# A change to a kernel

A Trainium2 kernel in raw Bass. Each change is traced through the code before it is run; then its result is given, and at the end why.

## The inputs

The reference program's inputs, by name, type and shape:

~~~text
x: float32 [64, 128, 256]
ctx_512: float32 [64, 128, 128]
fside_BxSxS_0: float32 [64, 128, 128]
L0_xattn_a_ln1_g: float32 [256]
L0_xattn_a_ln1_b: float32 [256]
L0_xattn_a_ln2_g: float32 [128]
L0_xattn_a_ln2_b: float32 [128]
L0_xattn_a_Wq: float32 [256, 256]
L0_xattn_a_bq: float32 [256]
L0_xattn_a_Wk: float32 [128, 256]
L0_xattn_a_bk: float32 [256]
L0_xattn_a_Wv: float32 [128, 256]
L0_xattn_a_bv: float32 [256]
L0_xattn_a_Wo: float32 [256, 256]
L0_xattn_a_bo: float32 [256]
L0_xattn_v_ln1_g: float32 [256]
L0_xattn_v_ln1_b: float32 [256]
L0_xattn_v_ln2_g: float32 [128]
L0_xattn_v_ln2_b: float32 [128]
L0_xattn_v_Wq: float32 [256, 256]
L0_xattn_v_bq: float32 [256]
L0_xattn_v_Wk: float32 [128, 256]
L0_xattn_v_bk: float32 [256]
L0_xattn_v_Wv: float32 [128, 256]
L0_xattn_v_bv: float32 [256]
L0_xattn_v_Wo: float32 [256, 256]
L0_xattn_v_bo: float32 [256]
L0_xattn_ln_g: float32 [256]
L0_xattn_ln_b: float32 [256]
L0_xattn_fc_W: float32 [256, 256]
L0_xattn_fc_b: float32 [256]
~~~

## The kernel

This version passes the check below. Parts that the changes do not touch are left out, as marked.

~~~python
import concourse.bass as bass
from concourse import mybir
from contextlib import ExitStack
FP32 = mybir.dt.float32
F32R = mybir.dt.float32r
ALU = mybir.AluOpType
ACT = mybir.ActivationFunctionType
AX = mybir.AxisListType
EPS = 1e-5
P = 128
WARM_UP = 24
RING = 4
def xattn_kernel(nc, x, ctx_in, fside, w_q, w_kv, w_o, fc_w, vector_cols, bias_rows, out):
    B, S, DT = x.shape
    E = w_q.shape[2]
    KT = DT // P
    KE = E // P
    PAIRS = B // 2
    SCALE = float(E) ** -0.5
    NORMS, BIASES = 8, 12
    LN1, LN2, LNF = (0, 3), (2, 5), 6
    BO, BFC = (0, 1), 2
# ... lines 23 to 27 left out
    with es:
        def sb(name, shape, dt=FP32):
            return es.enter_context(nc.sbuf_tensor(name, shape, dt))
        def pb(name):
            return es.enter_context(nc.psum_tensor(name, [P, 512], FP32))
        def sem(name):
            return es.enter_context(nc.semaphore(name))
        ident = sb("ident", [P, P])
        mean_dt = sb("mean_dt", [P, P])
# ... lines 37 to 40 left out
        cols = sb("cols", [P, 2 * NORMS + BIASES])
        shift_less_gain = sb("shift_less_gain", [P, NORMS])
        bias_cols = cols[:, 2 * NORMS:2 * NORMS + BIASES]
        rows = sb("rows", [1, 3, E])
        wq = sb("wq", [P, 2, KT, E])
        wkv = sb("wkv", [P, 2, 2, E])
        wo = sb("wo", [P, 2, KE, DT])
        wf = sb("wf", [P, KT, DT])
        gained_q = sb("gained_q", [P, 2, KT, E])
        gained_kv = sb("gained_kv", [P, 2, 2, E])
        row_sum = sb("row_sum", [P, BIASES])
        added_row = sb("added_row", [P, BIASES])
        scaled_f = sb("scaled_f", [P, KT, DT])
        f2 = sb("f2", [P, KT, DT])
        q2T = sb("q2T", [P, 2, KE, DT])
        k2T = sb("k2T", [P, 2, KE, P])
        v2T = sb("v2T", [P, 2, KE, P])
        m_hi = sb("m_hi", [P, 2, KT, P], F32R)
        m_lo = sb("m_lo", [P, 2, KT, P], F32R)
# ... lines 60 to 95 left out
        result = sb("result", [P, 2, 2, DT])
        bank_xT, bank_cT, bank_s, bank_pT = pb("bank_xT"), pb("bank_cT"), pb("bank_s"), pb("bank_pT")
        bank_ac, bank_u, bank_y, bank_f = pb("bank_ac"), pb("bank_u"), pb("bank_y"), pb("bank_f")
        ident_made, consts_made, half_made = sem("ident_made"), sem("consts_made"), sem("half_made")
        cols_in, rows_in = sem("cols_in"), sem("rows_in")
        wq_in, wkv_in, wo_in, wf_in = sem("wq_in"), sem("wkv_in"), sem("wo_in"), sem("wf_in")
        diff_made, q_gained, kv_gained = sem("diff_made"), sem("q_gained"), sem("kv_gained")
        sums_made, sums_biased, rows_made = sem("sums_made"), sem("sums_biased"), sem("rows_made")
        q_turned, k_turned, v_turned = sem("q_turned"), sem("k_turned"), sem("v_turned")
        q2T_made, k2T_made, v2T_made = sem("q2T_made"), sem("k2T_made"), sem("v2T_made")
        f_scaled, f_means_made, f_folded = sem("f_scaled"), sem("f_means_made"), sem("f_folded")
        m_made, o_made = sem("m_made"), sem("o_made")
        hi_made, lo_made = sem("hi_made"), sem("lo_made")
        loaded = [sem(f"loaded{s}") for s in range(RING)]
        stored = [sem(f"stored{s}") for s in range(2)]
# ... lines 111 to 127 left out
        def is_pair(p):
            return not isinstance(p, int) or 0 <= p < PAIRS
        def wait_pairs(eng, semaphore, count):
            if not isinstance(count, int) or count > 0:
                eng.wait_ge(semaphore, count)
        def run_periods(eng, period, behind, ahead, skip=0, before={}):
            first = behind + skip
            rounds = (PAIRS - ahead - first) // RING
            after = first + rounds * RING
            for t in range(-ahead, first):
                before.get(t, lambda: None)()
                period(t, t)
            with eng.Fori(first, after - RING + 1, RING) as base:
                for j in range(RING):
                    period(base + j, first + j)
            for t in range(after, PAIRS + behind):
                period(t, t)
        q_banks, bank_k, bank_v, bank_sums = (bank_xT, bank_pT), bank_cT, bank_s, (bank_ac, bank_y)
        bank_m, bank_o, bank_fm = bank_u, bank_y, bank_f
        QK = 4 * KE
        def row_at(i, a, e):
            return (2 * i + a) * KE + e
        block = es.enter_context(nc.Block())
        @block.sync
        def _(sp):
            sp.dma_start(cols[:, :], vector_cols).then_inc(cols_in, 16)
            sp.dma_start(wq[:, :, :, :], w_q.rearrange("a (k p) e -> p a k e", p=P)).then_inc(wq_in, 16)
            sp.dma_start(wkv[:, :, :, :], w_kv.rearrange("a i p e -> p a i e")).then_inc(wkv_in, 16)
            def load(p, s):
                wait_pairs(sp, cn_ready, p - RING + 1)
                arrived = loaded[s % RING]
                sp.dma_start(x_all[:, bass.ds(p, 1), :, :], x_pairs[bass.ds(p, 1)].rearrange("p s b d -> s p b d")).then_inc(arrived, 16)
                sp.dma_start(raw[:, s % RING, 0, :, :], c_pairs[bass.ds(p, 1)].rearrange("p s b d -> s (p b) d")).then_inc(arrived, 16)
                sp.dma_start(raw[:, s % RING, 1, :, :], f_pairs[bass.ds(p, 1)].rearrange("p s b d -> s (p b) d")).then_inc(arrived, 16)
            def period(t, s):
                if is_pair(t - 4):
                    sp.wait_ge(out_ready, t - 4 + 1)
                    sp.dma_start(out_pairs[bass.ds(t - 4, 1)].rearrange("p s b d -> s (p b) d"),
                                 result[:, s % 2, :, :]).then_inc(stored[s % 2], 16)
                if is_pair(t + 5):
                    load(t + 5, s + 5)
            def load_wo():
                sp.dma_start(wo[:, :, :, :], w_o.rearrange("a (k p) d -> p a k d", p=P)).then_inc(wo_in, 16)
            def load_wf():
                sp.dma_start(rows[:, :, :], bias_rows).then_inc(rows_in, 16)
                sp.dma_start(wf[:, :, :], fc_w.rearrange("(k p) d -> p k d", p=P)).then_inc(wf_in, 16)
            run_periods(sp, period, 4, 5, before={-3: load_wf, -2: load_wo})
            for s in range(2):
                sp.wait_ge(stored[s], 16 * (PAIRS // 2))
        @block.gpsimd
        def _(pool):
            pool.memset(ident[:, :], 0.0).then_inc(ident_made, 1)
            pool.memset(eps[:, :], EPS)
            pool.memset(one[:, :], 1.0)
            pool.memset(minus_half[:, :], -0.5).then_inc(half_made, 1)
            pool.wait_ge(ident_made, 1)
            pool.affine_select(out=ident[:, :], in_=ident[:, :], compare_op=ALU.not_equal, fill=1.0,
                               base=0, pattern=[[-1, P]], channel_multiplier=1).then_inc(ident_made, 1)
            def norm_scalars(p, mv, mv_done, var_eps, var_done, rstd, rstd_done, prod, prod_done, offset, ready):
                pool.wait_ge(mv_done, p + 1)
                rows = var_eps.shape[1]
                pool.tensor_tensor(var_eps, mv[:, :, 1], eps[:, 0:rows], ALU.add).then_inc(var_done, 1)
                pool.wait_ge(var_done, p + 1)
                pool.tensor_tensor(rstd, var_eps, minus_half[:, 0:rows], ALU.pow).then_inc(rstd_done, 1)
                pool.wait_ge(rstd_done, p + 1)
                pool.tensor_tensor(prod, mv[:, :, 0], rstd, ALU.mult).then_inc(prod_done, 1)
                pool.wait_ge(prod_done, p + 1)
                pool.tensor_tensor(offset, one[:, 0:rows], prod, ALU.subtract).then_inc(ready, 1)
            pool.wait_ge(half_made, 1)
            def period(t, s):
                if is_pair(t + 2):
                    p, w = t + 2, s % 2
                    wait_pairs(pool, xn_ready, p - 1)
                    norm_scalars(p, in_mv[:, w], in_mv_done, in_var_eps[:, w], in_var_done, in_rstd[:, w],
                                 in_rstd_done, in_mean_rstd[:, w], in_prod_done, in_offset[:, w], in_norm_ready)
                    pool.wait_ge(in_norm_ready, p + 1)
                    wait_pairs(pool, ac_done, p - 3)
                if is_pair(t - 2):
                    w = s % 2
                    norm_scalars(t - 2, y_mv[:, w], y_mv_done, y_var_eps[:, w], y_var_done, y_rstd[:, w],
                                 y_rstd_done, y_mean_rstd[:, w], y_prod_done, y_offset[:, w], y_norm_ready)
                if is_pair(t + 2):
                    w, r = s % 2, (s + 2) % RING
                    for a in range(2):
                        for b in range(2):
                            i = 2 + 2 * a + b
                            last = pool.tensor_scalar(cn[:, r, a, b, :], raw[:, r, a, b, :], in_rstd[:, w, i:i + 1],
                                                      in_offset[:, w, i:i + 1], ALU.mult, ALU.add)
                    last.then_inc(cn_ready, 1)
                if is_pair(t):
                    w = s % 2
                    pool.wait_ge(inv_ready, t + 1)
                    wait_pairs(pool, pT_done, t - 1)
                    pool.tensor_tensor(attn[:, w], exps[:, w], inv_sum[:, w].unsqueeze(2).to_broadcast([P, 4, P]),
                                       ALU.mult).then_inc(attn_ready, 1)
            run_periods(pool, period, 2, 2)
        @block.scalar
        def _(act):
            def make_q2T():
                act.wait_ge(rows_made, 1)
                for a in range(2):
                    act.wait_ge(q_turned, a + 1)
                    for e in range(KE):
                        act.activation(q2T[:, a, e, :], q_banks[a][:, e * DT:(e + 1) * DT], ACT.Identity,
                                       bias=added_row[:, row_at(0, a, e):row_at(0, a, e) + 1]).then_inc(q2T_made, 1)
            def make_v2T():
                act.wait_ge(rows_made, 2)
                act.wait_ge(v_turned, 1)
                for a in range(2):
                    for e in range(KE):
                        at = (a * KE + e) * P
                        act.activation(v2T[:, a, e, :], bank_v[:, at:at + P], ACT.Identity,
                                       bias=added_row[:, row_at(2, a, e):row_at(2, a, e) + 1]).then_inc(v2T_made, 1)
            def make_m_hi():
                act.wait_ge(m_made, 1)
                act.activation(flat(m_hi), bank_m[:, :], ACT.Copy, scale=SCALE).then_inc(hi_made, 1)
            def make_o_f_hi():
                act.wait_ge(o_made, 1)
                act.activation(flat(o_hi), bank_o[:, :], ACT.Copy).then_inc(hi_made, 1)
                act.wait_ge(f_folded, 1)
                act.activation(flat(f_hi), flat(f2), ACT.Copy).then_inc(hi_made, 1)
            def make_v2T_m_hi():
                make_v2T()
                make_m_hi()
            make_q2T()
            def period(t, s):
                w, v = s % 2, (s + 1) % 2
                if is_pair(t - 3):
                    act.wait_ge(yT_done, t - 3 + 1)
                    act.activation(flat(yT_hi[v]), bank_ac[:, :], ACT.Copy).then_inc(yhi_ready, 1)
                if is_pair(t + 1):
                    act.wait_ge(xT_done, t + 1 + 1)
                    wait_pairs(act, u_done, t + 1 - 1)
                    act.activation(flat(xT_hi[v]), bank_xT[:, :], ACT.Copy).then_inc(xhi_ready, 1)
                if is_pair(t - 1):
                    act.wait_ge(pT_done, t - 1 + 1)
                    wait_pairs(act, ac_done, t - 1 - 1)
                    act.activation(flat(attnT[:, v]), bank_pT[:, :], ACT.Copy).then_inc(attnT_ready, 1)
                if is_pair(t + 1):
                    act.wait_ge(cT_done, t + 1 + 1)
                    wait_pairs(act, s_done, t + 1 - 1)
                    act.activation(flat(cT[:, v]), bank_cT[:, :], ACT.Copy).then_inc(cT_ready, 1)
                if is_pair(t + 2):
                    act.wait_ge(in_norm_ready, t + 2 + 1)
                    wait_pairs(act, xT_done, t + 2 - 1)
                    for b in range(2):
                        last = act.activation(xn[:, w, b, :], x_all[:, bass.ds(t + 2, 1), b, :], ACT.Identity,
                                              bias=in_offset[:, w, b:b + 1], scale=in_rstd[:, w, b:b + 1])
                    last.then_inc(xn_ready, 1)
                if is_pair(t - 1):
                    act.wait_ge(ac_done, t - 1 + 1)
                    wait_pairs(act, y_done, t - 1 - 1)
                    act.activation(flat(acT_hi[v]), bank_ac[:, :], ACT.Copy).then_inc(achi_ready, 1)
                if is_pair(t):
                    act.wait_ge(max_ready, t + 1)
                    wait_pairs(act, attn_ready, t - 1)
                    for i in range(4):
                        last = act.activation(exps[:, w, i, :], bank_s[:, i * P:(i + 1) * P], ACT.Exp,
                                              bias=neg_max[:, w, i:i + 1], accum_out=exp_sum[:, w, i:i + 1])
                    last.then_inc(exp_ready, 1)
                if is_pair(t + 1):
                    act.wait_ge(u_done, t + 1 + 1)
                    wait_pairs(act, s_done, t + 1 - 1)
                    act.activation(flat(uT[:, v]), bank_u[:, :], ACT.Copy).then_inc(uT_ready, 1)
                if is_pair(t - 2):
                    act.wait_ge(y_norm_ready, t - 2 + 1)
                    for b in range(2):
                        last = act.activation(yn[:, w, b, :], y[:, (s - 2) % RING, b, :], ACT.Identity,
                                              bias=y_offset[:, w, b:b + 1], scale=y_rstd[:, w, b:b + 1])
                    last.then_inc(yn_ready, 1)
            run_periods(act, period, 3, 2, before={-1: make_v2T_m_hi, 1: make_o_f_hi})
        @block.vector
        def _(dve):
            dve.memset(mean_dt[:, :], 1.0 / DT)
            dve.memset(mean_dc[:, :], 1.0 / P).then_inc(consts_made, 1)
            dve.wait_ge(cols_in, 16)
            dve.tensor_tensor(shift_less_gain[:, :], cols[:, NORMS:2 * NORMS], cols[:, 0:NORMS],
                              ALU.subtract).then_inc(diff_made, 1)
            def added_rows(n, cs, parts):
                dve.wait_ge(sums_made, n)
                dve.tensor_tensor(row_sum[:, cs], bank_sums[n - 1][:, cs], bias_cols[:, cs], ALU.add).then_inc(sums_biased, 1)
                dve.wait_ge(sums_biased, n)
                for lo, hi, width in parts:
                    last = dve.tensor_scalar(added_row[:, lo:hi], row_sum[:, lo:hi], 1.0 / width, None, ALU.mult)
                last.then_inc(rows_made, 1)
            dve.wait_ge(wq_in, 16)
            for a in range(2):
                for k in range(KT):
                    last = dve.tensor_scalar(gained_q[:, a, k, :], wq[:, a, k, :],
                                             cols[:, LN1[a] + k:LN1[a] + k + 1], None, ALU.mult)
                last.then_inc(q_gained, 1)
            dve.wait_ge(wkv_in, 16)
            for a in range(2):
                last = dve.tensor_scalar(gained_kv[:, a], wkv[:, a], cols[:, LN2[a]:LN2[a] + 1], None, ALU.mult)
            last.then_inc(kv_gained, 1)
            def make_k2T():
                added_rows(1, slice(0, QK), ((0, QK // 2, DT), (QK // 2, QK, P)))
                dve.wait_ge(rows_made, 1)
                dve.wait_ge(k_turned, 1)
                for a in range(2):
                    for e in range(KE):
                        at = (a * KE + e) * P
                        last = dve.tensor_scalar(k2T[:, a, e, :], bank_k[:, at:at + P],
                                                 added_row[:, row_at(1, a, e):row_at(1, a, e) + 1], None, ALU.add)
                last.then_inc(k2T_made, 1)
                added_rows(2, slice(QK, BIASES), ((QK, BIASES, P),))
            def scale_f_make_m_lo():
                dve.wait_ge(wf_in, 16)
                for k in range(KT):
                    last = dve.tensor_scalar(scaled_f[:, k, :], wf[:, k, :],
                                             shift_less_gain[:, LNF + k:LNF + k + 1], None, ALU.mult)
                last.then_inc(f_scaled, 1)
                dve.wait_ge(hi_made, 1)
                dve.scalar_tensor_tensor(flat(m_lo), bank_m[:, :], SCALE, flat(m_hi).bitcast(FP32),
                                         ALU.mult, ALU.subtract).then_inc(lo_made, 1)
            def fold_f():
                dve.wait_ge(f_means_made, 1)
                for k in range(KT):
                    last = dve.scalar_tensor_tensor(f2[:, k, :], wf[:, k, :], cols[:, LNF + k:LNF + k + 1],
                                                    bank_fm[:, 0:DT], ALU.mult, ALU.add)
                last.then_inc(f_folded, 1)
            def make_o_f_lo():
                dve.wait_ge(hi_made, 2)
                dve.tensor_tensor(flat(o_lo), bank_o[:, :], flat(o_hi).bitcast(FP32), ALU.subtract).then_inc(lo_made, 1)
                dve.wait_ge(hi_made, 3)
                dve.tensor_tensor(flat(f_lo), flat(f2), flat(f_hi).bitcast(FP32), ALU.subtract).then_inc(lo_made, 1)
            def period(t, s):
                w, v, r = s % 2, (s + 1) % 2, s % RING
                if is_pair(t - 2):
                    dve.wait_ge(y_bn_done, t - 2 + 1)
                    wait_pairs(dve, y_norm_ready, t - 2 - 1)
                if is_pair(t - 4):
                    p = t - 4
                    dve.wait_ge(f_done, p + 1)
                    wait_pairs(dve, stored[w], 8 * (p - w))
                    dve.tensor_tensor(flat(result[:, w]), bank_f[:, :], flat(y[:, r]), ALU.add).then_inc(out_ready, 1)
                if is_pair(t - 2):
                    for b in range(2):
                        last = dve.bn_aggr(y_mv[:, w, b, :], y_bn[:, w, b, :])
                    last.then_inc(y_mv_done, 1)
                if is_pair(t - 3):
                    dve.wait_ge(yhi_ready, t - 3 + 1)
                    dve.tensor_tensor(flat(yT_lo[v]), bank_ac[:, :], flat(yT_hi[v]).bitcast(FP32),
                                      ALU.subtract).then_inc(ylo_ready, 1)
                if is_pair(t + 1):
                    dve.wait_ge(xhi_ready, t + 1 + 1)
                    dve.tensor_tensor(flat(xT_lo[v]), bank_xT[:, :], flat(xT_hi[v]).bitcast(FP32),
                                      ALU.subtract).then_inc(xlo_ready, 1)
                if is_pair(t):
                    dve.wait_ge(s_done, t + 1)
                    wait_pairs(dve, exp_ready, t - 1)
                    dve.tensor_reduce(neg_max[:, w], bank_s[:, :].rearrange("p (i k) -> p i k", i=4), AX.X, ALU.max,
                                      negate=True).then_inc(max_ready, 1)
                if is_pair(t + 3):
                    dve.wait_ge(loaded[(s + 3) % RING], 12 * (t + 3 - (s + 3) % RING) + 48)
                    for b in range(2):
                        dve.bn_stats(in_bn[:, v, b, :], x_all[:, bass.ds(t + 3, 1), b, :])
                if is_pair(t - 1):
                    dve.wait_ge(achi_ready, t - 1 + 1)
                    dve.tensor_tensor(flat(acT_lo[v]), bank_ac[:, :], flat(acT_hi[v]).bitcast(FP32),
                                      ALU.subtract).then_inc(aclo_ready, 1)
                if is_pair(t + 3):
                    for i in range(4):
                        last = dve.bn_stats(in_bn[:, v, 2 + i, :], raw[:, (s + 3) % RING, i // 2, i % 2, :])
                    last.then_inc(in_bn_done, 1)
                    wait_pairs(dve, in_norm_ready, t + 3 - 1)
                    dve.wait_ge(in_bn_done, t + 3 + 1)
                if is_pair(t):
                    dve.wait_ge(exp_ready, t + 1)
                    wait_pairs(dve, attn_ready, t - 1)
                    dve.reciprocal(inv_sum[:, w], exp_sum[:, w]).then_inc(inv_ready, 1)
                if is_pair(t + 3):
                    for i in range(6):
                        last = dve.bn_aggr(in_mv[:, v, i, :], in_bn[:, v, i, :])
                    last.then_inc(in_mv_done, 1)
                if is_pair(t - 1):
                    p = t - 1
                    dve.wait_ge(y_done, p + 1)
                    dve.tensor_tensor(y[:, (s - 1) % RING], bank_y[:, :].rearrange("p (b d) -> p b d", b=2),
                                      x_all[:, bass.ds(p, 1), :, :].rearrange("p o b d -> p (o b) d"),
                                      ALU.add).then_inc(y_ready, 1)
                    dve.wait_ge(y_ready, p + 1)
                    for b in range(2):
                        last = dve.bn_stats(y_bn[:, v, b, :], y[:, (s - 1) % RING, b, :])
                    last.then_inc(y_bn_done, 1)
            run_periods(dve, period, 4, 3, skip=2, before={-2: make_k2T, -1: scale_f_make_m_lo, 0: fold_f, 1: make_o_f_lo})
        @block.tensor
        def _(pe):
            pe.wait_ge(ident_made, 2)
            for _ in range(WARM_UP):
                pe.transpose(bank_f[:, 0:P], ident[:, :], ident[:, :])
            pe.wait_ge(diff_made, 1)
            pe.wait_ge(wq_in, 16)
            for a in range(2):
                for e in range(KE):
                    at = row_at(0, a, e)
                    for k in range(KT):
                        pe.matmul(bank_sums[0][:, at:at + 1], wq[:, a, k, e * P:(e + 1) * P],
                                  shift_less_gain[:, LN1[a] + k:LN1[a] + k + 1], start=(k == 0), stop=(k == KT - 1))
            for a in range(2):
                pe.wait_ge(q_gained, a + 1)
                for e in range(KE):
                    for k in range(KT):
                        at = (e * KT + k) * P
                        last = pe.transpose(q_banks[a][:, at:at + P], gained_q[:, a, k, e * P:(e + 1) * P], ident[:, :])
                last.then_inc(q_turned, 1)
            pe.wait_ge(wkv_in, 16)
            pe.wait_ge(kv_gained, 1)
            for i, (bank, done) in enumerate(((bank_k, k_turned), (bank_v, v_turned))):
                for a in range(2):
                    for e in range(KE):
                        at = row_at(1 + i, a, e)
                        last = pe.matmul(bank_sums[i][:, at:at + 1], wkv[:, a, i, e * P:(e + 1) * P],
                                         shift_less_gain[:, LN2[a]:LN2[a] + 1], start=True, stop=True)
                last.then_inc(sums_made, 1)
                for a in range(2):
                    for e in range(KE):
                        at = (a * KE + e) * P
                        last = pe.transpose(bank[:, at:at + P], gained_kv[:, a, i, e * P:(e + 1) * P], ident[:, :])
                last.then_inc(done, 1)
            pe.wait_ge(k2T_made, 1)
            for a in range(2):
                pe.wait_ge(q2T_made, KE * (a + 1))
                for k in range(KT):
                    at = (a * KT + k) * P
                    for e in range(KE):
                        last = pe.matmul(bank_m[:, at:at + P], q2T[:, a, e, k * P:(k + 1) * P], k2T[:, a, e, :],
                                         start=(e == 0), stop=(e == KE - 1))
            last.then_inc(m_made, 1)
            def make_f_means():
                pe.wait_ge(consts_made, 1)
                pe.wait_ge(rows_in, 16)
                pe.wait_ge(f_scaled, 1)
                for k in range(KT):
                    pe.matmul(bank_fm[:, 0:DT], mean_dt[:, :], scaled_f[:, k, :], start=(k == 0), stop=False)
                pe.matmul(bank_fm[:, 0:DT], mean_dt[0:1, :], rows[0:1, BFC, :], start=False,
                          stop=True).then_inc(f_means_made, 1)
            def make_o():
                pe.wait_ge(wo_in, 16)
                pe.wait_ge(v2T_made, 2 * KE)
                for a in range(2):
                    o = bank_o[:, a * DT:(a + 1) * DT]
                    for e in range(KE):
                        pe.matmul(o, v2T[:, a, e, :], wo[:, a, e, :], start=(e == 0), stop=False)
                    last = pe.matmul(o, mean_dc[0:1, :], rows[0:1, BO[a], :], start=False, stop=True)
                last.then_inc(o_made, 1)
            def period(t, s):
                w, v = s % 2, (s + 1) % 2
                if is_pair(t + 1):
# ... lines 477 to 479 left out
                    for k in range(KT):
                        for b in range(2):
                            at = (2 * k + b) * P
                            last = pe.transpose(bank_xT[:, at:at + P], xn[:, v, b, k * P:(k + 1) * P], ident[:, :])
                    last.then_inc(xT_done, 1)
                if is_pair(t - 1):
                    pe.wait_ge(attn_ready, t - 1 + 1)
                    wait_pairs(pe, attnT_ready, t - 1)
                    for i in range(4):
                        last = pe.transpose(bank_pT[:, i * P:(i + 1) * P], attn[:, v, i, :], ident[:, :])
                    last.then_inc(pT_done, 1)
                if isinstance(t, int) and t == -1:
                    make_f_means()
                if is_pair(t + 1):
                    p, r = t + 1, (s + 1) % RING
                    pe.wait_ge(cn_ready, p + 1)
                    wait_pairs(pe, cT_ready, p)
                    for a in range(2):
                        for b in range(2):
                            at = (2 * a + b) * P
                            last = pe.transpose(bank_cT[:, at:at + P], cn[:, r, a, b, :], ident[:, :])
                    last.then_inc(cT_done, 1)
                if is_pair(t):
                    pe.wait_ge(cT_ready, t + 1)
                    pe.wait_ge(uT_ready, t + 1)
                    if isinstance(t, int) and t == 0:
                        pe.wait_ge(v2T_made, 2 * KE)
                    wait_pairs(pe, exp_ready, t)
                    for a in range(2):
                        for b in range(2):
                            at = (2 * a + b) * P
                            last = pe.matmul(bank_s[:, at:at + P], uT[:, w, a, b, :], cT[:, w, a, b, :],
                                             start=True, stop=True)
                    last.then_inc(s_done, 1)
# ... lines 514 to 520 left out
                if isinstance(t, int) and t == -1:
                    pe.wait_ge(lo_made, 1)
                if is_pair(t + 1):
                    pe.wait_ge(xhi_ready, t + 1 + 1)
                    wait_pairs(pe, uT_ready, t + 1)
                    for a in range(2):
# ... lines 527 to 532 left out
                        for k in range(KT):
                            last = pe.matmul(u, m_hi[:, a, k, :], xT_lo[v][:, k, :], start=False, stop=(k == KT - 1))
                    last.then_inc(u_done, 1)
                if isinstance(t, int) and t == 1:
                    pe.wait_ge(lo_made, 3)
                if is_pair(t - 1):
                    pe.wait_ge(achi_ready, t - 1 + 1)
                    wait_pairs(pe, y_ready, t - 1)
                    for b in range(2):
                        o = bank_y[:, b * DT:(b + 1) * DT]
                        for a in range(2):
                            pe.matmul(o, acT_hi[v][:, 2 * a + b, :], o_hi[:, a, :], start=(a == 0), stop=False)
# ... lines 545 to 547 left out
                        for a in range(2):
                            last = pe.matmul(o, acT_lo[v][:, 2 * a + b, :], o_hi[:, a, :], start=False, stop=(a == 1))
                    last.then_inc(y_done, 1)
                if is_pair(t - 3):
                    pe.wait_ge(ylo_ready, t - 3 + 1)
                    wait_pairs(pe, out_ready, t - 3)
                    for b in range(2):
                        o = bank_f[:, b * DT:(b + 1) * DT]
                        for k in range(KT):
                            pe.matmul(o, yT_hi[v][:, k, b, :], f_hi[:, k, :], start=(k == 0), stop=False)
# ... lines 558 to 560 left out
                if is_pair(t - 2):
                    pe.wait_ge(yn_ready, t - 2 + 1)
                    wait_pairs(pe, aclo_ready, min(t, PAIRS) if isinstance(t, int) else t)
                    for k in range(KT):
                        for b in range(2):
                            at = (2 * k + b) * P
                            last = pe.transpose(bank_ac[:, at:at + P], yn[:, w, b, k * P:(k + 1) * P], ident[:, :])
                    last.then_inc(yT_done, 1)
            run_periods(pe, period, 3, 1, skip=1, before={0: make_o})
def flat(ap):
    ap = ap[:]
    names = " ".join("abcdef"[:len(ap.shape) - 1])
    return ap.rearrange(f"p {names} -> p ({names})") if len(ap.shape) > 2 else ap
def kernel(**inputs):
# ... lines 575 to 593 left out
    for name, a in laid.items():
        a = _np.ascontiguousarray(a)
        arrays[f"in_{name}"] = a
        args.append(nc.dram_tensor(f"in_{name}", a.shape, _mybir.dt.from_np(a.dtype), kind="ExternalInput").ap())
    shape = laid["x"].shape
    args.append(nc.dram_tensor("out_0", shape, _mybir.dt.from_np(laid["x"].dtype), kind="ExternalOutput").ap())
# ... lines 600 to 603 left out
~~~

## The check

Each version is built for the chip and then run in the instruction-level simulator with its race detector on. The run must end, and the outputs must be finite and agree with the reference within bounds. A version can fail by a data race, a semaphore race, a deadlock, NaN or inf, wrong values, a read of memory that it has not written, or a refusal by the build. The simulator fills memory that was never written with NaN and refuses most reads of bytes that still belong to an earlier tile.

## Change 1, to the kernel above

~~~diff
--- before.py
+++ after.py
@@ -8,7 +8,7 @@
 AX = mybir.AxisListType
 EPS = 1e-5
 P = 128
-WARM_UP = 24
+WARM_UP = 16
 RING = 4
 def xattn_kernel(nc, x, ctx_in, fside, w_q, w_kv, w_o, fc_w, vector_cols, bias_rows, out):
     B, S, DT = x.shape
@@ -46,10 +46,12 @@
         wkv = sb("wkv", [P, 2, 2, E])
         wo = sb("wo", [P, 2, KE, DT])
         wf = sb("wf", [P, KT, DT])
-        gained_q = sb("gained_q", [P, 2, KT, E])
-        gained_kv = sb("gained_kv", [P, 2, 2, E])
-        row_sum = sb("row_sum", [P, BIASES])
-        added_row = sb("added_row", [P, BIASES])
+        turn_q = sb("turn_q", [P, 2, KT, P + 1])
+        share_kv = sb("share_kv", [P, 2])
+        turn_kv = sb("turn_kv", [P, 2, P])
+        first_exp = sb("first_exp", [P, 1])
+        bias_share = sb("bias_share", [P, BIASES])
+        added_q = sb("added_q", [P, 2, KE])
         scaled_f = sb("scaled_f", [P, KT, DT])
         f2 = sb("f2", [P, KT, DT])
         q2T = sb("q2T", [P, 2, KE, DT])
@@ -99,8 +101,8 @@
         ident_made, consts_made, half_made = sem("ident_made"), sem("consts_made"), sem("half_made")
         cols_in, rows_in = sem("cols_in"), sem("rows_in")
         wq_in, wkv_in, wo_in, wf_in = sem("wq_in"), sem("wkv_in"), sem("wo_in"), sem("wf_in")
-        diff_made, q_gained, kv_gained = sem("diff_made"), sem("q_gained"), sem("kv_gained")
-        sums_made, sums_biased, rows_made = sem("sums_made"), sem("sums_biased"), sem("rows_made")
+        diff_made, share_made = sem("diff_made"), sem("share_made")
+        turn_q_made, turn_kv_made, added_q_made = sem("turn_q_made"), sem("turn_kv_made"), sem("added_q_made")
         q_turned, k_turned, v_turned = sem("q_turned"), sem("k_turned"), sem("v_turned")
         q2T_made, k2T_made, v2T_made = sem("q2T_made"), sem("k2T_made"), sem("v2T_made")
         f_scaled, f_means_made, f_folded = sem("f_scaled"), sem("f_means_made"), sem("f_folded")
@@ -142,17 +144,17 @@
                     period(base + j, first + j)
             for t in range(after, PAIRS + behind):
                 period(t, t)
-        q_banks, bank_k, bank_v, bank_sums = (bank_xT, bank_pT), bank_cT, bank_s, (bank_ac, bank_y)
+        q_banks, bank_k, bank_v = ((bank_xT, bank_pT), (bank_ac, bank_y)), bank_cT, bank_f
         bank_m, bank_o, bank_fm = bank_u, bank_y, bank_f
-        QK = 4 * KE
-        def row_at(i, a, e):
+        q_parts = [[q_banks[a][e][:, 0:KT * (P + 1)].rearrange("p (k n) -> p k n", k=KT) for e in range(KE)]
+                   for a in range(2)]
+        def bias_at(i, a, e):
             return (2 * i + a) * KE + e
         block = es.enter_context(nc.Block())
         @block.sync
         def _(sp):
             sp.dma_start(cols[:, :], vector_cols).then_inc(cols_in, 16)
             sp.dma_start(wq[:, :, :, :], w_q.rearrange("a (k p) e -> p a k e", p=P)).then_inc(wq_in, 16)
-            sp.dma_start(wkv[:, :, :, :], w_kv.rearrange("a i p e -> p a i e")).then_inc(wkv_in, 16)
             def load(p, s):
                 wait_pairs(sp, cn_ready, p - RING + 1)
                 arrived = loaded[s % RING]
@@ -166,12 +168,14 @@
                                  result[:, s % 2, :, :]).then_inc(stored[s % 2], 16)
                 if is_pair(t + 5):
                     load(t + 5, s + 5)
+            def load_wkv():
+                sp.dma_start(wkv[:, :, :, :], w_kv.rearrange("a i p e -> p a i e")).then_inc(wkv_in, 16)
             def load_wo():
                 sp.dma_start(wo[:, :, :, :], w_o.rearrange("a (k p) d -> p a k d", p=P)).then_inc(wo_in, 16)
             def load_wf():
                 sp.dma_start(rows[:, :, :], bias_rows).then_inc(rows_in, 16)
                 sp.dma_start(wf[:, :, :], fc_w.rearrange("(k p) d -> p k d", p=P)).then_inc(wf_in, 16)
-            run_periods(sp, period, 4, 5, before={-3: load_wf, -2: load_wo})
+            run_periods(sp, period, 4, 5, before={-4: load_wkv, -2: load_wf, -1: load_wo})
             for s in range(2):
                 sp.wait_ge(stored[s], 16 * (PAIRS // 2))
         @block.gpsimd
@@ -224,32 +228,30 @@
         @block.scalar
         def _(act):
             def make_q2T():
-                act.wait_ge(rows_made, 1)
+                act.wait_ge(q_turned, 2)
+                act.wait_ge(added_q_made, 1)
                 for a in range(2):
-                    act.wait_ge(q_turned, a + 1)
                     for e in range(KE):
-                        act.activation(q2T[:, a, e, :], q_banks[a][:, e * DT:(e + 1) * DT], ACT.Identity,
-                                       bias=added_row[:, row_at(0, a, e):row_at(0, a, e) + 1]).then_inc(q2T_made, 1)
+                        act.activation(q2T[:, a, e, :].rearrange("p (k n) -> p k n", k=KT), q_parts[a][e][:, :, 0:P],
+                                       ACT.Identity, bias=added_q[:, a, e:e + 1]).then_inc(q2T_made, 1)
+            def make_m_hi():
+                act.wait_ge(m_made, 1)
+                act.activation(flat(m_hi), bank_m[:, :], ACT.Copy, scale=SCALE).then_inc(hi_made, 1)
             def make_v2T():
-                act.wait_ge(rows_made, 2)
                 act.wait_ge(v_turned, 1)
                 for a in range(2):
                     for e in range(KE):
                         at = (a * KE + e) * P
                         act.activation(v2T[:, a, e, :], bank_v[:, at:at + P], ACT.Identity,
-                                       bias=added_row[:, row_at(2, a, e):row_at(2, a, e) + 1]).then_inc(v2T_made, 1)
-            def make_m_hi():
-                act.wait_ge(m_made, 1)
-                act.activation(flat(m_hi), bank_m[:, :], ACT.Copy, scale=SCALE).then_inc(hi_made, 1)
-            def make_o_f_hi():
+                                       bias=bias_share[:, bias_at(2, a, e):bias_at(2, a, e) + 1]).then_inc(v2T_made, 1)
+            def make_o_hi():
                 act.wait_ge(o_made, 1)
                 act.activation(flat(o_hi), bank_o[:, :], ACT.Copy).then_inc(hi_made, 1)
+            def make_f_hi():
                 act.wait_ge(f_folded, 1)
                 act.activation(flat(f_hi), flat(f2), ACT.Copy).then_inc(hi_made, 1)
-            def make_v2T_m_hi():
-                make_v2T()
-                make_m_hi()
-            make_q2T()
+            act.wait_ge(consts_made, 1)
+            act.activation(first_exp[:, :], mean_dt[:, 0:1], ACT.Exp)
             def period(t, s):
                 w, v = s % 2, (s + 1) % 2
                 if is_pair(t - 3):
@@ -259,6 +261,10 @@
                     act.wait_ge(xT_done, t + 1 + 1)
                     wait_pairs(act, u_done, t + 1 - 1)
                     act.activation(flat(xT_hi[v]), bank_xT[:, :], ACT.Copy).then_inc(xhi_ready, 1)
+                if isinstance(t, int) and t == -1:
+                    make_m_hi()
+                if isinstance(t, int) and t == 1:
+                    make_o_hi()
                 if is_pair(t - 1):
                     act.wait_ge(pT_done, t - 1 + 1)
                     wait_pairs(act, ac_done, t - 1 - 1)
@@ -295,7 +301,9 @@
                         last = act.activation(yn[:, w, b, :], y[:, (s - 2) % RING, b, :], ACT.Identity,
                                               bias=y_offset[:, w, b:b + 1], scale=y_rstd[:, w, b:b + 1])
                     last.then_inc(yn_ready, 1)
-            run_periods(act, period, 3, 2, before={-1: make_v2T_m_hi, 1: make_o_f_hi})
+                if isinstance(t, int) and t == 2:
+                    make_f_hi()
+            run_periods(act, period, 3, 2, before={-2: make_q2T, 1: make_v2T})
         @block.vector
         def _(dve):
             dve.memset(mean_dt[:, :], 1.0 / DT)
@@ -303,52 +311,59 @@
             dve.wait_ge(cols_in, 16)
             dve.tensor_tensor(shift_less_gain[:, :], cols[:, NORMS:2 * NORMS], cols[:, 0:NORMS],
                               ALU.subtract).then_inc(diff_made, 1)
-            def added_rows(n, cs, parts):
-                dve.wait_ge(sums_made, n)
-                dve.tensor_tensor(row_sum[:, cs], bank_sums[n - 1][:, cs], bias_cols[:, cs], ALU.add).then_inc(sums_biased, 1)
-                dve.wait_ge(sums_biased, n)
-                for lo, hi, width in parts:
-                    last = dve.tensor_scalar(added_row[:, lo:hi], row_sum[:, lo:hi], 1.0 / width, None, ALU.mult)
-                last.then_inc(rows_made, 1)
-            dve.wait_ge(wq_in, 16)
+            dve.wait_ge(ident_made, 2)
+            dve.wait_ge(diff_made, 1)
             for a in range(2):
                 for k in range(KT):
-                    last = dve.tensor_scalar(gained_q[:, a, k, :], wq[:, a, k, :],
-                                             cols[:, LN1[a] + k:LN1[a] + k + 1], None, ALU.mult)
-                last.then_inc(q_gained, 1)
-            dve.wait_ge(wkv_in, 16)
+                    dve.tensor_scalar(turn_q[:, a, k, 0:P], ident[:, :], cols[:, LN1[a] + k:LN1[a] + k + 1], None, ALU.mult)
+                last = dve.tensor_scalar(turn_q[:, a, :, P], shift_less_gain[:, LN1[a]:LN1[a] + KT], 1.0 / DT, None, ALU.mult)
+            last.then_inc(turn_q_made, 1)
             for a in range(2):
-                last = dve.tensor_scalar(gained_kv[:, a], wkv[:, a], cols[:, LN2[a]:LN2[a] + 1], None, ALU.mult)
-            last.then_inc(kv_gained, 1)
-            def make_k2T():
-                added_rows(1, slice(0, QK), ((0, QK // 2, DT), (QK // 2, QK, P)))
-                dve.wait_ge(rows_made, 1)
+                last = dve.tensor_scalar(share_kv[:, a:a + 1], shift_less_gain[:, LN2[a]:LN2[a] + 1], 1.0 / P, None, ALU.mult)
+            last.then_inc(share_made, 1)
+            dve.tensor_scalar(bias_share[:, 0:2 * KE], bias_cols[:, 0:2 * KE], 1.0 / DT, None, ALU.mult)
+            dve.tensor_scalar(bias_share[:, 2 * KE:], bias_cols[:, 2 * KE:], 1.0 / P, None, ALU.mult).then_inc(share_made, 1)
+            dve.wait_ge(share_made, 1)
+            for a in range(2):
+                last = dve.tensor_scalar(turn_kv[:, a, :], ident[:, :], cols[:, LN2[a]:LN2[a] + 1],
+                                         share_kv[:, a:a + 1], ALU.mult, ALU.add)
+            last.then_inc(turn_kv_made, 1)
+            def make_added_q_k2T():
+                dve.wait_ge(share_made, 2)
+                dve.wait_ge(q_turned, 2)
+                for a in range(2):
+                    for e in range(KE):
+                        last = dve.tensor_scalar(added_q[:, a, e:e + 1], q_parts[a][e][:, 0, P:P + 1],
+                                                 bias_share[:, bias_at(0, a, e):bias_at(0, a, e) + 1],
+                                                 q_parts[a][e][:, 1, P:P + 1], ALU.add, ALU.add)
+                last.then_inc(added_q_made, 1)
                 dve.wait_ge(k_turned, 1)
                 for a in range(2):
                     for e in range(KE):
                         at = (a * KE + e) * P
                         last = dve.tensor_scalar(k2T[:, a, e, :], bank_k[:, at:at + P],
-                                                 added_row[:, row_at(1, a, e):row_at(1, a, e) + 1], None, ALU.add)
+                                                 bias_share[:, bias_at(1, a, e):bias_at(1, a, e) + 1], None, ALU.add)
                 last.then_inc(k2T_made, 1)
-                added_rows(2, slice(QK, BIASES), ((QK, BIASES, P),))
-            def scale_f_make_m_lo():
+            def make_m_lo():
+                dve.wait_ge(hi_made, 1)
+                dve.scalar_tensor_tensor(flat(m_lo), bank_m[:, :], SCALE, flat(m_hi).bitcast(FP32),
+                                         ALU.mult, ALU.subtract).then_inc(lo_made, 1)
+            def scale_f():
                 dve.wait_ge(wf_in, 16)
                 for k in range(KT):
                     last = dve.tensor_scalar(scaled_f[:, k, :], wf[:, k, :],
                                              shift_less_gain[:, LNF + k:LNF + k + 1], None, ALU.mult)
                 last.then_inc(f_scaled, 1)
-                dve.wait_ge(hi_made, 1)
-                dve.scalar_tensor_tensor(flat(m_lo), bank_m[:, :], SCALE, flat(m_hi).bitcast(FP32),
-                                         ALU.mult, ALU.subtract).then_inc(lo_made, 1)
             def fold_f():
                 dve.wait_ge(f_means_made, 1)
                 for k in range(KT):
                     last = dve.scalar_tensor_tensor(f2[:, k, :], wf[:, k, :], cols[:, LNF + k:LNF + k + 1],
                                                     bank_fm[:, 0:DT], ALU.mult, ALU.add)
                 last.then_inc(f_folded, 1)
-            def make_o_f_lo():
+            def make_o_lo():
                 dve.wait_ge(hi_made, 2)
                 dve.tensor_tensor(flat(o_lo), bank_o[:, :], flat(o_hi).bitcast(FP32), ALU.subtract).then_inc(lo_made, 1)
+            def make_f_lo():
                 dve.wait_ge(hi_made, 3)
                 dve.tensor_tensor(flat(f_lo), flat(f2), flat(f_hi).bitcast(FP32), ALU.subtract).then_inc(lo_made, 1)
             def period(t, s):
@@ -373,11 +388,17 @@
                     dve.wait_ge(xhi_ready, t + 1 + 1)
                     dve.tensor_tensor(flat(xT_lo[v]), bank_xT[:, :], flat(xT_hi[v]).bitcast(FP32),
                                       ALU.subtract).then_inc(xlo_ready, 1)
+                if isinstance(t, int) and t == -1:
+                    make_m_lo()
+                if isinstance(t, int) and t == 1:
+                    make_o_lo()
                 if is_pair(t):
                     dve.wait_ge(s_done, t + 1)
                     wait_pairs(dve, exp_ready, t - 1)
                     dve.tensor_reduce(neg_max[:, w], bank_s[:, :].rearrange("p (i k) -> p i k", i=4), AX.X, ALU.max,
                                       negate=True).then_inc(max_ready, 1)
+                if isinstance(t, int) and t == 3:
+                    make_f_lo()
                 if is_pair(t + 3):
                     dve.wait_ge(loaded[(s + 3) % RING], 12 * (t + 3 - (s + 3) % RING) + 48)
                     for b in range(2):
@@ -410,41 +431,30 @@
                     for b in range(2):
                         last = dve.bn_stats(y_bn[:, v, b, :], y[:, (s - 1) % RING, b, :])
                     last.then_inc(y_bn_done, 1)
-            run_periods(dve, period, 4, 3, skip=2, before={-2: make_k2T, -1: scale_f_make_m_lo, 0: fold_f, 1: make_o_f_lo})
+            run_periods(dve, period, 4, 3, skip=2, before={-2: make_added_q_k2T, 1: scale_f, 3: fold_f})
         @block.tensor
         def _(pe):
             pe.wait_ge(ident_made, 2)
             for _ in range(WARM_UP):
                 pe.transpose(bank_f[:, 0:P], ident[:, :], ident[:, :])
-            pe.wait_ge(diff_made, 1)
+            pe.wait_ge(turn_q_made, 1)
             pe.wait_ge(wq_in, 16)
             for a in range(2):
                 for e in range(KE):
-                    at = row_at(0, a, e)
                     for k in range(KT):
-                        pe.matmul(bank_sums[0][:, at:at + 1], wq[:, a, k, e * P:(e + 1) * P],
-                                  shift_less_gain[:, LN1[a] + k:LN1[a] + k + 1], start=(k == 0), stop=(k == KT - 1))
-            for a in range(2):
-                pe.wait_ge(q_gained, a + 1)
-                for e in range(KE):
-                    for k in range(KT):
-                        at = (e * KT + k) * P
-                        last = pe.transpose(q_banks[a][:, at:at + P], gained_q[:, a, k, e * P:(e + 1) * P], ident[:, :])
+                        last = pe.matmul(q_parts[a][e][:, k, :], wq[:, a, k, e * P:(e + 1) * P], turn_q[:, a, k, :],
+                                         start=True, stop=True)
                 last.then_inc(q_turned, 1)
-            pe.wait_ge(wkv_in, 16)
-            pe.wait_ge(kv_gained, 1)
-            for i, (bank, done) in enumerate(((bank_k, k_turned), (bank_v, v_turned))):
-                for a in range(2):
-                    for e in range(KE):
-                        at = row_at(1 + i, a, e)
-                        last = pe.matmul(bank_sums[i][:, at:at + 1], wkv[:, a, i, e * P:(e + 1) * P],
-                                         shift_less_gain[:, LN2[a]:LN2[a] + 1], start=True, stop=True)
-                last.then_inc(sums_made, 1)
+            def turn(i, bank, done):
                 for a in range(2):
                     for e in range(KE):
                         at = (a * KE + e) * P
-                        last = pe.transpose(bank[:, at:at + P], gained_kv[:, a, i, e * P:(e + 1) * P], ident[:, :])
+                        last = pe.matmul(bank[:, at:at + P], wkv[:, a, i, e * P:(e + 1) * P], turn_kv[:, a, :],
+                                         start=True, stop=True)
                 last.then_inc(done, 1)
+            pe.wait_ge(turn_kv_made, 1)
+            pe.wait_ge(wkv_in, 16)
+            turn(0, bank_k, k_turned)
             pe.wait_ge(k2T_made, 1)
             for a in range(2):
                 pe.wait_ge(q2T_made, KE * (a + 1))
@@ -482,14 +492,16 @@
                             at = (2 * k + b) * P
                             last = pe.transpose(bank_xT[:, at:at + P], xn[:, v, b, k * P:(k + 1) * P], ident[:, :])
                     last.then_inc(xT_done, 1)
+                if isinstance(t, int) and t == 1:
+                    make_o()
+                if isinstance(t, int) and t == 2:
+                    make_f_means()
                 if is_pair(t - 1):
                     pe.wait_ge(attn_ready, t - 1 + 1)
                     wait_pairs(pe, attnT_ready, t - 1)
                     for i in range(4):
                         last = pe.transpose(bank_pT[:, i * P:(i + 1) * P], attn[:, v, i, :], ident[:, :])
                     last.then_inc(pT_done, 1)
-                if isinstance(t, int) and t == -1:
-                    make_f_means()
                 if is_pair(t + 1):
                     p, r = t + 1, (s + 1) % RING
                     pe.wait_ge(cn_ready, p + 1)
@@ -502,8 +514,6 @@
                 if is_pair(t):
                     pe.wait_ge(cT_ready, t + 1)
                     pe.wait_ge(uT_ready, t + 1)
-                    if isinstance(t, int) and t == 0:
-                        pe.wait_ge(v2T_made, 2 * KE)
                     wait_pairs(pe, exp_ready, t)
                     for a in range(2):
                         for b in range(2):
@@ -534,7 +544,7 @@
                             last = pe.matmul(u, m_hi[:, a, k, :], xT_lo[v][:, k, :], start=False, stop=(k == KT - 1))
                     last.then_inc(u_done, 1)
                 if isinstance(t, int) and t == 1:
-                    pe.wait_ge(lo_made, 3)
+                    pe.wait_ge(lo_made, 2)
                 if is_pair(t - 1):
                     pe.wait_ge(achi_ready, t - 1 + 1)
                     wait_pairs(pe, y_ready, t - 1)
@@ -548,6 +558,8 @@
                         for a in range(2):
                             last = pe.matmul(o, acT_lo[v][:, 2 * a + b, :], o_hi[:, a, :], start=False, stop=(a == 1))
                     last.then_inc(y_done, 1)
+                if isinstance(t, int) and t == 3:
+                    pe.wait_ge(lo_made, 3)
                 if is_pair(t - 3):
                     pe.wait_ge(ylo_ready, t - 3 + 1)
                     wait_pairs(pe, out_ready, t - 3)
@@ -566,7 +578,7 @@
                             at = (2 * k + b) * P
                             last = pe.transpose(bank_ac[:, at:at + P], yn[:, w, b, k * P:(k + 1) * P], ident[:, :])
                     last.then_inc(yT_done, 1)
-            run_periods(pe, period, 3, 1, skip=1, before={0: make_o})
+            run_periods(pe, period, 3, 1, skip=1, before={0: lambda: turn(1, bank_v, v_turned)})
 def flat(ap):
     ap = ap[:]
     names = " ".join("abcdef"[:len(ap.shape) - 1])
~~~

### Trace

1. The hunks, in order:
- WARM_UP goes from 24 to 16 transposes into bank_f.
- SBUF: gained_q, gained_kv, row_sum and added_row leave; turn_q, share_kv, turn_kv, first_exp, bias_share and added_q come in.
- Semaphores: q_gained, kv_gained, sums_made, sums_biased and rows_made leave; share_made, turn_q_made, turn_kv_made and added_q_made come in.
- Banks: q uses (xT, pT) and (ac, y), v moves from bank_s to bank_f, and q_parts views 258 columns.
- sync: wkv loads before t=-4, rows and wf before -2, wo before -1.
- scalar: q2T before -2, m_hi inside -1, v2T before 1, o_hi inside 1, f_hi at the end of 2; a first Exp is added.
- vector: the turn matrices and shares are made up front; added_q and k2T before -2, m_lo inside -1, scale_f before 1, o_lo inside 1, fold_f before 3, f_lo inside 3.
- tensor: the q and kv matmuls replace the transposes; v turns before 0; make_o runs inside t=1, make_f_means inside t=2; the lo_made waits become 2 at t=1 and 3 at t=3; one v2T_made wait is removed.

2. Shapes. BIASES=12 equals 3·2·KE, so KE=2; the two DT halves of bank_y give DT=256 and KT=2. `q_parts` takes 2·129=258 fp32 columns, or 1032 bytes, inside one 2 KiB bank. Each 129-column matmul writes its own range with start=True and stop=True, and nothing accumulates across them. turn_q grows little against gained_q, and turn_kv shrinks against gained_kv, so space closes.

3. Arithmetic of q. Column n<128 of turn_q is ident times gain, giving wq[n,e]·gain[n]. Column 128 holds diff/256, giving the sum share for that k. `added_q` adds both k shares and bias/256, which equals the old (sum+bias)/DT. For kv, `ident*gain + share_kv` gives the gained value plus sum/128, and bias/128 is added later. bias_at gives 0..3, 4..7 and 8..11, and the scaling splits at 4 as before. The values agree.

4. Is the added_q instruction legal, with in0 and its second scalar in PSUM? The Trainium skill, on PSUM, limits VectorE to one PSUM tensor input and says pointer scalars do not count. Both scalars are fp32. This closes.

5. New names and their writers. turn_q waits ident_made 2 and diff_made 1; the PE waits turn_q_made. turn_kv waits share_made 1, which only the share_kv increment reaches first on the in-order vector queue. bias_share increments it to 2, and make_added_q_k2T waits 2. Scalar reads bias_share in make_v2T with no share_made wait, but it waited added_q_made earlier, and that increment follows the vector wait on 2. first_exp reads mean_dt after consts_made, whose increment sits on the following VectorE memset. No hole here.

6. Reuse of the q banks. The PE reaches t=-1 after k2T_made 1 and q2T_made 4. q2T_made 4 means scalar has read all four banks, and scalar had waited added_q_made, so the vector reads are done too. bank_xT and bank_cT are safe at t=-1; bank_y and bank_pT come later.

7. Do bank_f readers survive its three users? v writes it before t=0, after the PE's own warm-up. make_o at t=1 waits v2T_made 4, hence all scalar reads are over. make_f_means writes it at t=2. The f matmuls at t=3 follow `pe.wait_ge(lo_made, 3)`, which needs hi_made 3, which needs f_folded. The order holds.

8. Deadlock by hand. t=-1: PE xT for pair 0, scalar xT_hi, then m_hi on m_made 1; vector xT_lo, then m_lo; PE waits lo_made 1 before u. t=1: scalar v2T comes before its period, PE xT for pair 2 needs xn_ready 3 from scalar period 0, then make_o, o_hi, o_lo and lo_made 2. t=2: scalar's f_hi is its last item and waits f_folded from vector before 3. Vector period 2 needs exp_ready 3 and achi_ready 2, both earlier in scalar period 2, and y_done 2 from a PE that holds f_scaled from vector before 1. t=3: f_lo waits hi_made 3, already available. The special values of t fall below first (scalar 3, PE 4, vector 6), so all are ints. No cycle appears in the printed lines.

9. Waits moved with blocks. make_f_means holds `pe.wait_ge(consts_made, 1)` and `pe.wait_ge(rows_in, 16)`. Before the change it ran at t=-1 and make_o at t=0, so make_o inherited both. Now make_o runs at t=1 and make_f_means at t=2. make_o's own waits are `wo_in` 16 and `v2T_made` 4, yet it reads `mean_dc[0:1, :]` and `rows[0:1, BO[a], :]`. For mean_dc, turn_q_made follows both memsets on VectorE's strict FIFO. What covers rows?

10. rows is written by `sp.dma_start(rows[:, :, :], bias_rows).then_inc(rows_in, 16)` before sync period -2. The only printed wait on rows_in is the one now at t=2. The wo DMA is issued later on the same queue, before -1. Does wo_in 16 imply rows has landed? The Trainium skill's DMA page says completion is not FIFO per issuing engine, and that the same queue does not order a DMA against a dependent one; each needs its own completion semaphore.

11. An indirect path through another engine would need a rows_in wait elsewhere. Vector's scale_f waits wf_in, scalar none of these, and sync only out_ready, cn_ready and stored. v2T_made descends from wkv_in and the shares. None carries rows_in. Lines 477-479 and 514-520 in the tensor period are not printed and are not counted as supplying it. Thus the PE read of rows at t=1 is unordered with the DMA write. In time the small DMA has probably landed by then, so finite, correct values are likely even though the order is missing.

12. Weighing. The bank reuse, the arithmetic and the waiting chain close. The fault standing is make_o reading rows ahead of the rows_in wait, present on every schedule as a missing order. A stale or NaN value would need a late DMA, so the race detector should meet it first. The forecast is a data race on rows between the sync DMA and the tensor matmul; the remaining doubt is whether the detector treats the later wo DMA on that queue as covering it.

Verdict before the run: it fails with a data race (chance of passing: 17 in 100).

### Result

The version passed the check.

## Why change 1 passed

A near version deadlocked:

~~~text
DeadlockException: Deadlock detected!
simulate(): machine quiescent with 30 timeline(s) still parked — deadlock:
  core 0 I-1101: parked on SemWait { wait: SyncWait { sync_type: semaphore, id: 125, ant_name: Some("hi_made"), wait_mode: sem_ge_imm, wait_value: Some(3), wait_reg: None }, receive_overhead_ns: 7 }
  core 0 I-1992: parked on SemWait { wait: SyncWait { sync_type: semaphore, id: 167, ant_name: Some("aclo_ready"), wait_mode: sem_ge_imm, wait_value: Some(3), wait_reg: None }, receive_overhead_ns: 29 }
[cut]
~~~

From that version to this one:

~~~diff
--- before.py
+++ after.py
@@ -302,5 +302,7 @@
                                               bias=y_offset[:, w, b:b + 1], scale=y_rstd[:, w, b:b + 1])
                     last.then_inc(yn_ready, 1)
-            run_periods(act, period, 3, 2, before={-2: make_q2T, 1: make_v2T, 3: make_f_hi})
+                if isinstance(t, int) and t == 2:
+                    make_f_hi()
+            run_periods(act, period, 3, 2, before={-2: make_q2T, 1: make_v2T})
         @block.vector
         def _(dve):
~~~

The easiest place to break is the extra work tied to one period number. `run_periods` calls `before.get(t, ...)` only for `t in range(-ahead, first)`, where `first = behind + skip`. Scalar runs with `3, 2`, so `first` is 3 and its keys reach only -2 to 2. The near version had `3: make_f_hi` there: the key is never looked up, and the loop from 3 has no hook. `hi_made` then gets its m and o increments and stays at 2. The first message line, `hi_made` with `wait_value: Some(3)`, fits `dve.wait_ge(hi_made, 3)` in `make_f_lo`. Vector parks in period 3 before the third `aclo_ready` increment, which explains the other line. Its waiter is likely on the tensor engine in the unprinted lines 545-547, ahead of the read of `acT_lo`; the `min(t, PAIRS)` wait stands behind `pe.wait_ge(lo_made, 3)` in period 3 and is not reached.

`if isinstance(t, int) and t == 2: make_f_hi()` keeps the new version right. It ends scalar period 2 and waits `f_folded`. Tensor period 2 makes the means, and vector's key 3 is legal since its `first` is 6. Neither needs scalar period 3. The rule comes from the code.

`make_o` reads `rows` without an earlier printed `rows_in` wait. It waits `wo_in` 16, from a later DMA on the same queue. Whether the checker credits that order is likely but not shown by a message.

On a chip. No chip run of this version is shown, and a pass in the simulator leaves that open.

The trace in hindsight. Step 10 went wrong. It took "completion is not FIFO per issuing engine" as deciding, without working out which SDMA engines each DMA uses. The Trainium skill's DMA page gives the case of a later k = 1 DMA after an earlier k = 16 one. Here it is reversed: `wo` has 128 partitions outermost on both sides, so k = 16, and `rows` was issued earlier on the same queue. The page says each engine's semaphore write lands only after every earlier write from that engine, so `wo_in` 16 covers `rows` by that mechanism. The page's warning against relying on a shared queue concerns a dependent DMA; this reader is a matmul behind a full count.

Step 11's claim that no path carries the order falls with it, as does step 12's finding. Step 9 covered `mean_dc` by VectorE order alone; scalar's `consts_made` wait and then `q2T_made` also cover it. Step 8 was right that scalar's values lie below 3, though it did not name this as the riskiest place. Step 2 was wrong that `turn_q` grows against `gained_q`: with E=256 it shrinks from 1024 to 516 fp32 values per partition, so its conclusion on space still holds.

To carry over. When one-off work is keyed to a period number, check the key against each engine's own `range(-ahead, first)`. When a DMA's wait is dropped in favour of a later DMA's on the same HWDGE queue, work out k for both: a later k = 16 count covers earlier writes, a later k = 1 count does not cover an earlier k = 16 DMA.
